# Moving the layer-norm shift to the Vector engine and the gate-input evacuation to the Scalar engine, with the FFN scale folded into the weights and the residual added by matmul

A Trainium2 kernel in raw Bass, reviewed for correctness before it was run.

## The reference

~~~python
import numpy as np
import jax
import jax.numpy as jnp
def _softmax(x, axis=-1):
    return jax.nn.softmax(x, axis=axis)
def _gelu(x):
    return jax.nn.gelu(x, approximate=True)
def _silu(x):
    return jax.nn.silu(x)
def _sigmoid(x):
    return jax.nn.sigmoid(x)
def _layernorm(x, axis=-1, eps=1e-05):
    m = jnp.mean(x, axis=axis, keepdims=True)
    v = jnp.var(x, axis=axis, keepdims=True)
    return (x - m) / jnp.sqrt(v + eps)
def _scatter_add(tgt, idx, src, axis=0):
    return tgt.at[idx].add(src)
def _segment_sum(src, seg, n):
    return jax.ops.segment_sum(src, seg, n)
kernel_name = 'mk_recurrent_d1_jaxref_r4_5c5fb3'
def setup_inputs(seed: int=0):
    np.random.seed(seed)
    _w = jnp.asarray
    def _L0_attn_setup():
        import jax, jax.numpy as jnp
        import numpy as np
        D_INNER, D_STATE, DT_RANK = (256, 16, 32)
        def _selective_scan(x, x_proj_w, dt_proj_w, dt_proj_b, A_log, Dp):
            A = -jnp.exp(A_log)
            dbc = jnp.einsum('bld,nd->bln', x, x_proj_w)
            delta, Bm, Cm = jnp.split(dbc, [DT_RANK, DT_RANK + D_STATE], axis=-1)
            delta = jax.nn.softplus(jnp.einsum('blr,dr->bld', delta, dt_proj_w) + dt_proj_b)
            deltaA = jnp.exp(delta[..., None] * A)
            BX = delta[..., None] * Bm[:, :, None, :] * x[..., None]
            def comb(e1, e2):
                a1, b1 = e1
                a2, b2 = e2
                return (a2 * a1, a2 * b1 + b2)
            _, hs = jax.lax.associative_scan(comb, (deltaA, BX), axis=1)
            y = jnp.einsum('blds,bls->bld', hs, Cm)
            return y + Dp * x
        key = jax.random.key(seed)
        ks = jax.random.split(key, 12)
        B, L = (4, 512)
        A_row = jnp.log(jnp.arange(1, D_STATE + 1, dtype=jnp.float32))
        A_log = jnp.tile(A_row[None, :], (D_INNER, 1))
        s = 0.02
        return {'x': jax.random.normal(ks[0], (B, L, D_INNER), jnp.float32), 'x_proj_w': jax.random.normal(ks[1], (DT_RANK + 2 * D_STATE, D_INNER), jnp.float32) * s, 'dt_proj_w': jax.random.normal(ks[2], (D_INNER, DT_RANK), jnp.float32) * DT_RANK ** (-0.5), 'dt_proj_b': jax.random.normal(ks[3], (D_INNER,), jnp.float32) * 0.1 - 4.0, 'A_log': A_log, 'D': jnp.ones((D_INNER,), jnp.float32), 'x_proj_b_w': jax.random.normal(ks[4], (DT_RANK + 2 * D_STATE, D_INNER), jnp.float32) * s, 'dt_proj_b_w': jax.random.normal(ks[5], (D_INNER, DT_RANK), jnp.float32) * DT_RANK ** (-0.5), 'dt_proj_b_b': jax.random.normal(ks[6], (D_INNER,), jnp.float32) * 0.1 - 4.0, 'A_b_log': A_log, 'D_b': jnp.ones((D_INNER,), jnp.float32)}
    _L0_attn_in = _L0_attn_setup()
    def _L0_ffn_setup():
        import jax, jax.numpy as jnp
        import numpy as np
        B, S, H = (8, 1024, 256)
        NAV = 128
        E = 8
        F = 2 * H
        key = jax.random.key(seed)
        ks = jax.random.split(key, 12)
        def w(k, shape, fan_in):
            return jax.random.normal(k, shape, dtype=jnp.float32) / np.sqrt(fan_in)
        return {'hidden_states': jax.random.normal(ks[0], (B, S, H), dtype=jnp.float32), 'Wp1': w(ks[1], (H, NAV), H), 'bp1': jnp.zeros((NAV,), jnp.float32), 'Wp2': w(ks[2], (NAV, E), NAV), 'bp2': jnp.zeros((E,), jnp.float32), 'W1': w(ks[3], (E, H, F), H), 'b1': jnp.zeros((E, F), jnp.float32), 'W2': w(ks[4], (E, F, H), F), 'b2': jnp.zeros((E, H), jnp.float32), 'Wo': w(ks[5], (H, H), H), 'bo': jnp.zeros((H,), jnp.float32)}
    _L0_ffn_in = _L0_ffn_setup()
    _d = {'L0_attn_x': _L0_attn_in['x'], 'L0_attn_x_proj_w': _L0_attn_in['x_proj_w'], 'L0_attn_dt_proj_w': _L0_attn_in['dt_proj_w'], 'L0_attn_dt_proj_b': _L0_attn_in['dt_proj_b'], 'L0_attn_A_log': _L0_attn_in['A_log'], 'L0_attn_D': _L0_attn_in['D'], 'L0_attn_x_proj_b_w': _L0_attn_in['x_proj_b_w'], 'L0_attn_dt_proj_b_w': _L0_attn_in['dt_proj_b_w'], 'L0_attn_dt_proj_b_b': _L0_attn_in['dt_proj_b_b'], 'L0_attn_A_b_log': _L0_attn_in['A_b_log'], 'L0_attn_D_b': _L0_attn_in['D_b'], 'L0_ffn_Wp1': _L0_ffn_in['Wp1'], 'L0_ffn_bp1': _L0_ffn_in['bp1'], 'L0_ffn_Wp2': _L0_ffn_in['Wp2'], 'L0_ffn_bp2': _L0_ffn_in['bp2'], 'L0_ffn_W1': _L0_ffn_in['W1'], 'L0_ffn_b1': _L0_ffn_in['b1'], 'L0_ffn_W2': _L0_ffn_in['W2'], 'L0_ffn_b2': _L0_ffn_in['b2'], 'L0_ffn_Wo': _L0_ffn_in['Wo'], 'L0_ffn_bo': _L0_ffn_in['bo']}
    _x0 = _d['L0_attn_x']
    _d['L0_attn_x'] = jax.random.normal(jax.random.fold_in(jax.random.key(seed), 1), (32, 512, 256), dtype=_x0.dtype)
    del _x0
    return _d
def reference(L0_attn_x, L0_attn_x_proj_w, L0_attn_dt_proj_w, L0_attn_dt_proj_b, L0_attn_A_log, L0_attn_D, L0_attn_x_proj_b_w, L0_attn_dt_proj_b_w, L0_attn_dt_proj_b_b, L0_attn_A_b_log, L0_attn_D_b, L0_ffn_Wp1, L0_ffn_bp1, L0_ffn_Wp2, L0_ffn_bp2, L0_ffn_W1, L0_ffn_b1, L0_ffn_W2, L0_ffn_b2, L0_ffn_Wo, L0_ffn_bo):
    def _L0_attn_ref(x, x_proj_w, dt_proj_w, dt_proj_b, A_log, D, x_proj_b_w, dt_proj_b_w, dt_proj_b_b, A_b_log, D_b):
        import jax, jax.numpy as jnp
        import numpy as np
        D_INNER, D_STATE, DT_RANK = (256, 16, 32)
        def _selective_scan(x, x_proj_w, dt_proj_w, dt_proj_b, A_log, Dp):
            A = -jnp.exp(A_log)
            dbc = jnp.einsum('bld,nd->bln', x, x_proj_w)
            delta, Bm, Cm = jnp.split(dbc, [DT_RANK, DT_RANK + D_STATE], axis=-1)
            delta = jax.nn.softplus(jnp.einsum('blr,dr->bld', delta, dt_proj_w) + dt_proj_b)
            deltaA = jnp.exp(delta[..., None] * A)
            BX = delta[..., None] * Bm[:, :, None, :] * x[..., None]
            def comb(e1, e2):
                a1, b1 = e1
                a2, b2 = e2
                return (a2 * a1, a2 * b1 + b2)
            _, hs = jax.lax.associative_scan(comb, (deltaA, BX), axis=1)
            y = jnp.einsum('blds,bls->bld', hs, Cm)
            return y + Dp * x
        y = _selective_scan(x, x_proj_w, dt_proj_w, dt_proj_b, A_log, D)
        xb = x[:, ::-1]
        yb = _selective_scan(xb, x_proj_b_w, dt_proj_b_w, dt_proj_b_b, A_b_log, D_b)
        return y + yb[:, ::-1]
    def _L0_ffn_ref(hidden_states, Wp1, bp1, Wp2, bp2, W1, b1, W2, b2, Wo, bo):
        import jax, jax.numpy as jnp
        import numpy as np
        B, S, H = (8, 1024, 256)
        NAV = 128
        E = 8
        F = 2 * H
        last = hidden_states[:, -1, :]
        logits = jax.nn.gelu(last @ Wp1 + bp1, approximate=False) @ Wp2 + bp2
        action_probs = jax.nn.softmax(logits, axis=-1)
        sel = jnp.argmax(action_probs, axis=-1)
        w1 = W1[sel]
        w2 = W2[sel]
        h = jax.nn.gelu(jnp.einsum('bsh,bhf->bsf', hidden_states, w1) + b1[sel][:, None, :], approximate=False)
        reasoned = jnp.einsum('bsf,bfh->bsh', h, w2) + b2[sel][:, None, :]
        out = reasoned @ Wo + bo
        return hidden_states + 0.3 * out
    x = L0_attn_x
    xn = _layernorm(x, axis=-1)
    s = _L0_attn_ref(xn, L0_attn_x_proj_w, L0_attn_dt_proj_w, L0_attn_dt_proj_b, L0_attn_A_log, L0_attn_D, L0_attn_x_proj_b_w, L0_attn_dt_proj_b_w, L0_attn_dt_proj_b_b, L0_attn_A_b_log, L0_attn_D_b)
    g = _silu(_L0_ffn_ref(xn, L0_ffn_Wp1, L0_ffn_bp1, L0_ffn_Wp2, L0_ffn_bp2, L0_ffn_W1, L0_ffn_b1, L0_ffn_W2, L0_ffn_b2, L0_ffn_Wo, L0_ffn_bo))
    x = x + s * g
    return x
_drawn_inputs = setup_inputs
def setup_inputs(seed=0):
    import zlib
    import numpy as np
    out = dict(_drawn_inputs(seed))
    spreads = {'L0_attn_D': (1.0, 0.2),
     'L0_attn_D_b': (1.0, 0.2),
     'L0_ffn_bp1': (0.0, 0.1),
     'L0_ffn_bp2': (0.0, 0.1),
     'L0_ffn_b1': (0.0, 0.774),
     'L0_ffn_b2': (0.0, 0.505),
     'L0_ffn_bo': (0.0, 0.496)}
    factors = {'L0_attn_x_proj_w': 8.0,
     'L0_attn_dt_proj_w': 8.0,
     'L0_attn_dt_proj_b': 8.0,
     'L0_attn_A_log': 8.0,
     'L0_attn_x_proj_b_w': 8.0,
     'L0_attn_dt_proj_b_w': 8.0,
     'L0_attn_dt_proj_b_b': 8.0,
     'L0_attn_A_b_log': 8.0}
    for name, (base, spread) in spreads.items():
        noise = np.random.default_rng([zlib.crc32(name.encode()), seed]).standard_normal(out[name].shape)
        drawn = base * np.exp(spread * noise) if base else spread * noise
        out[name] = jnp.asarray(drawn.astype(out[name].dtype))
    for name, factor in factors.items():
        out[name] = (out[name] * factor).astype(out[name].dtype)
    return out
~~~

## The kernel before

This version passed the check below.

Parts that the change does not touch are left out, as marked.

~~~python
import concourse.bass as bass
from concourse import mybir
from contextlib import ExitStack
def mamba_moe_block(nc, x, xw_f, dtw_f, dtb_f, alog_f, d_f, xw_b, dtw_b, dtb_b, alog_b, d_b,
                    wp1, bp1, wp2, bp2, w1, b1, w2, b2, wo, bo,
                    w2o_dram, bias_dram, b_dram, out):
    f32, bf16, u32 = mybir.dt.float32, mybir.dt.bfloat16, mybir.dt.uint32
    f32r = mybir.dt.float32r
    ALU, ACT = mybir.AluOpType, mybir.ActivationFunctionType
    NB, T, D = x.shape
    P = 128
    DT = D // P
    C = T // P
    N = alog_f.shape[1]
    R = dtw_f.shape[1]
    NE, _, F = w1.shape
    FT = F // P
    STEPS = 2 * N
    UNITS = 13
    RING = 4
    DSLOTS = 2
    HSLOTS = 4
    BRING, CRING, C_AHEAD = 6, 5, 3
    TSLOTS, XSLOTS = 3, 3
    MEAN, SCALE, SHIFT, NORM = 0, 1, 6, 6
    TRANS, XNT, PROJECT, HIGH, LOW = (6, 7), (8, 9), (8, 9), 11, 12
    B_TURN, B_COPY = 11, 13
    EXPAND, ABS = (14, 15, 24, 25), (16, 17, 26, 27)
    EXP, LN, SQUARE, RATIO = (18, 27), (19, 28), (20, 29), (21, 30)
    LOG1P, STEPSIZE, DX, CUT = (26, 36), (27, 39), (28, 43), (29, 44)
    DX_TURN, DX_COPY = (28, 29, 44, 45), (30, 31, 46, 47)
    FFN_IN, HIDDEN, GELU = (16, 16, 18, 18, 20, 20, 22, 22), (18, 20, 22, 24), 31
    FFN_OUT, GATE = (31, 31, 32, 32, 34, 34, 35, 35), (35, 38)
    FFN_OUT_FIRST, GATE_FIRST = (33, 33, 34, 34, 36, 36, 37, 37), (36, 38)
    Y_OUT, Y_RESIDUAL = 1, 4
    SKIP = {0: ((0, 0), (2, 0)), 1: ((0, 1), (1, 0), (1, 1), (2, 1)), 4: ((3, 0), (3, 1))}
    TURNED, SCALED_AT, TURN_LEAD = (5, 6, 8, 9, 11, 13, 14, 15, 22, 24, 26, 28, 29, 30), (1, 2, 3, 4, 5, 7, 9, 10, 17, 19, 21, 23, 24, 25), 3
    POOL_B = [s for s in range(STEPS) if s not in TURNED]
    POOL_C, C_LAG, ADD_LAG = (2, 4, 5, 7, 9, 10, 11, 12, 16, 18, 20, 22, 24, 26, 27), 4, 2
    ON_DVE = [s for s in range(STEPS) if s not in POOL_C]
    NT, NBX, ND, NPC = len(TURNED), len(POOL_B), len(ON_DVE), len(POOL_C)
    ADDED = [s for i in range(STEPS + ADD_LAG) for s in ((i - ADD_LAG,) if i - ADD_LAG in POOL_C else ()) + ((i,) if i in ON_DVE else ())]
    FIRST_TURNED = [next(i for i, s in enumerate(TURNED) if s >= g * N) for g in range(2)]
    NO_CARRY, LEAST_RATE = 1e20, 1e-16
    AHEAD, AHEAD_NEXT = {5: 8, 14: 22, 15: 24, 16: 26, 23: 28, 26: 29, 27: 30}, {29: 5}
    EPS = 1e-5
    LN_SCALE, LN_SHIFT = 0.6110144853591919, 0.6499999761581421
    SQ_SCALE, SQ_SHIFT = 0.19103506207466125, -1.1882922649383545
    RATIO_SCALE, RATIO_SHIFT = -0.547777533531189, -0.11567272990942001
    ctx = ExitStack()
    with ctx:
        def sb(name, shape, dt=f32):
            return ctx.enter_context(nc.sbuf_tensor(name, shape, dt))
        def pb2(name, shape):
            return ctx.enter_context(nc.psum_tensor(name, shape, f32))
        def sem(name):
            return ctx.enter_context(nc.semaphore(name))
# ... lines 58 to 93 left out
        pmax = sb("pmax", [NB, 8])
        pidx = sb("pidx", [NB, 8], u32)
        expert_row = sb("expert_row", [1, NB], u32)
        xin = sb("xin", [P, C, D])
        stats = sb("stats", [P, C, 6])
        mv = sb("mv", [P, C, 2])
        lnv = sb("lnv", [P, C])
        rs = sb("rs", [P, C])
        nvar = sb("nvar", [P, C])
        nmean = sb("nmean", [P, C])
        rsq = sb("rsq", [P, C])
        nwt = sb("nwt", [P, C])
        half_eps = sb("half_eps", [P, 1])
        shift = sb("shift", [P, C])
        xn = sb("xn", [P, C, D])
        xnT = sb("xnT", [P, 2, DT, T])
        high = sb("high", [P, T], f32r)
        low = sb("low", [P, T], f32r)
        dbc = sb("dbc", [P, 2, 2, T], f32r)
# ... lines 113 to 129 left out
        bx = sb("bx", [P, RING, DT, T])
        hs = sb("hs", [P, HSLOTS, DT, T])
        hc = sb("hc", [P, RING, DT, T])
        xres = sb("xres", [P, C, D])
        og = sb("og", [P, C, D])
        xw_raw, xl, xnl, wp1_sb = (decay_sb[:, 0, 0, 0:D], decay_sb[0:NB, 0, 0, D:2 * D], decay_sb[0:NB, 0, 1, 0:D],
                                   decay_sb[:, 0, 1, D:2 * D].rearrange("p (k m) -> p k m", k=DT))
        dtw_raw = decay_sb[:, 1, 0, :].rearrange("p (g k m) -> p g k m", g=2, k=DT)
        wo_sb = decay_sb[:, 1, 1, :].rearrange("p (k n) -> p k n", k=DT)
        bo_row, bias_rest, bias_rest2 = dxb[0:1, 0, 0, :], dxb[0:NE, 0, 1, :], dxb[0:NE, 0, 2, :]
        w2_in = (w2o_sb, xres)
        w2T_sb = [hc[:, a, :, :] for a in range(2)]
        w2T = [w2T_sb[a].rearrange("p a (j k f) -> p (a j) k f", k=DT, f=P) for a in range(2)]
        w2o_st = (og, zz)
        dps = [pb2("decay0", [P, DT, T]), pb2("decay1", [P, DT, T])]
        cps = pb2("c", [P, T])
        yps = pb2("y", [P, C, D])
        fps = pb2("front", [P, T])
        y_bank = [yps[:, 2 * h:2 * h + 2, :].rearrange("p c d -> p (c d)") for h in range(2)]
# ... lines 149 to 162 left out
        s_log1p, s_delta, s_dx = (sem(n) for n in ("log1p_done", "delta_done", "dx_done"))
        s_gelu, s_zz, s_gate = (sem(n) for n in ("gelu_done", "zz_done", "gate_done"))
        s_dbc, s_ratio = sem("dbc_moved"), sem("ratio_done")
        s_sqr = sem("newton_operands")
        s_nwt, s_xnwt = sem("newton_steps"), sem("router_newton_steps")
        s_wo, s_dsum = sem("wo_loaded"), sem("skip_weights_summed")
        s_w2, s_w2st = (sem("w2_loaded0"), sem("w2_loaded1")), (sem("w2o_stored0"), sem("w2o_stored1"))
        s_w2T, s_w2Tc, s_w2o, s_w2oc = (sem(n) for n in ("w2T_ready", "w2T_copied", "w2o_ready", "w2o_copied"))
        s_bias, s_biasc, s_biasst, s_b2T, s_dtz = (sem(n) for n in ("bias_ready", "bias_parts", "bias_stored", "b2T_loaded", "dtw_zeroed"))
        s_proj, s_bstored = sem("projected_copied"), sem("b_stored")
        s_bsb, s_bx = [sem(f"b_loaded{i}") for i in range(BRING)], sem("bx_done")
        s_decay, s_scan, s_cps, s_hc, s_red = (sem(n) for n in ("decay_done", "scan_done", "c_psum", "hc_done", "sum_states_done"))
        s_cut, s_diag, s_decay_sb = sem("delta_cut"), sem("skip_diagonal"), sem("decay_turned_done")
        s_csb, s_hcp = [sem(f"c_loaded{i}") for i in range(CRING)], sem("hc_pool_done")
        s_bturn, s_btok = sem("b_turned"), sem("b_tokens_copied")
        s_dxturn, s_dxT = sem("dx_turned"), sem("dx_tokens_copied")
        s_dxb, s_bxT = sem("dx_scaled"), sem("bx_turned")
        s_passed = sem("wait_passed")
        s_yg, s_out, s_store = sem("yg_done"), sem("out_done"), sem("stored")
# ... lines 182 to 350 left out
        def _(pool):
            nc.gpsimd.memset(dtw_raw[:, :, :, :], 0.0).then_inc(s_dtz, 1)
            nc.gpsimd.memset(ident[:, :], 0.0).then_inc(s_ident0, 1)
            nc.gpsimd.memset(ones_row[:, :], 1.0).then_inc(s_const, 1)
            nc.gpsimd.memset(eps[:, :], EPS).then_inc(s_const, 1)
            nc.gpsimd.memset(half_eps[:, :], -0.5 * EPS).then_inc(s_const, 1)
            nc.gpsimd.memset(sq_shift[:, :], SQ_SHIFT).then_inc(s_const, 1)
            nc.gpsimd.memset(ratio_shift[:, :], RATIO_SHIFT).then_inc(s_const, 1)
            nc.gpsimd.memset(ln_shift[:, :], LN_SHIFT).then_inc(s_const, 1)
            nc.gpsimd.memset(ones3[:, :], 1.0).then_inc(s_const, 1)
            pool.wait_ge(s_ident0, 1)
            nc.gpsimd.affine_select(out=ident[:, :], in_=ident[:, :], compare_op=ALU.not_equal, fill=1.0, base=0,
                                    pattern=[[-1, P]], channel_multiplier=1).then_inc(s_ident, 1)
            def step_x(row, par, g):
                pool.wait_ge(s_delta, row * 2 + g + 1)
                pool.wait_ge(s_xnT, row * 2 + 2)
                wait(pool, s_dxturn, (row - 1) * 2 * DT + g * DT + DT)
                nc.gpsimd.tensor_tensor(dx[:, g, :, :], delta[:, g * (1 + par), :, :], xnT[:, par, :, :], ALU.mult).then_inc(s_dx, 1)
            def cut(row, par, g):
                pool.wait_ge(s_dx, row * 2 + g + 1)
                later, edge = (1, 0) if g == 0 else (0, T - 1)
                nc.gpsimd.memset(delta[:, g * (1 + par), later, edge:edge + 1], NO_CARRY).then_inc(s_cut, 1)
            def log1p(row, g):
                pool.wait_ge(s_ratio, row * 2 + g + 1)
                nc.gpsimd.tensor_tensor(lg[:, :, :], lg[:, :, :], ex[:, g, :, :], ALU.mult).then_inc(s_log1p, 1)
            def step_size(row, par, g):
                pool.wait_ge(s_log1p, row * 2 + g + 1)
                pool.wait_ge(s_relu, row * 4 + 2 * g + 2)
                nc.gpsimd.tensor_tensor(delta[:, g * (1 + par), :, :], lg[:, :, :], delta[:, g * (1 + par), :, :], ALU.add).then_inc(s_delta, 1)
            def times_c(row, s):
                pool.wait_ge(s_scan, row * STEPS + s + 1)
                i = row * NPC + on_pool(s)
                pool.wait_ge(s_csb[i % CRING], i // CRING * 16 + 16)
                wait(pool, s_red, added_through(row, s - RING))
                nc.gpsimd.tensor_tensor(hc[:, s % RING, :, :], hs[:, s % HSLOTS, :, :],
                                        c_sb[:, i % CRING, :].unsqueeze(1).broadcast_to([P, DT, T]), ALU.mult).then_inc(s_hcp, 1)
            def times_b(row, s):
                g, i = s // N, row * NBX + on_bx(s)
                pool.wait_ge(s_bsb[i % BRING], i // BRING * 16 + 16)
                if s % N == 0:
                    pool.wait_ge(s_dx, row * 2 + g + 1)
                used = i - RING
                wait(pool, s_scan, used // NBX * STEPS + POOL_B[used % NBX] + 1)
                nc.gpsimd.tensor_tensor(bx[:, i % RING, :, :], dx[:, g, :, :],
                                        b_sb[:, i % BRING, :].unsqueeze(1).broadcast_to([P, DT, T]),
                                        ALU.mult).then_inc(s_bx, 1)
            def residual(row):
                pool.wait_ge(s_yg, row + 1)
                pool.wait_ge(s_xr, row * 16 + 16)
                nc.gpsimd.tensor_tensor(og[:, :, :], og[:, :, :], xres[:, :, :], ALU.add).then_inc(s_out, 1)
            def shift_of(row):
                wait_alone(pool, s_sqr, row * 3 + 3)
                wait(pool, s_xn, row * C)
                G = nc.gpsimd
                G.tensor_tensor(nwt[:, :], rsq[:, :], nvar[:, :], ALU.mult).then_inc(s_nwt, 1)
                wait_alone(pool, s_nwt, row * 3 + 1)
                G.tensor_scalar(nwt[:, :], nwt[:, :], 1.5, None, ALU.add).then_inc(s_nwt, 1)
                pool.wait_ge(s_nwt, row * 3 + 2)
                G.tensor_tensor(rs[:, :], nwt[:, :], rs[:, :], ALU.mult).then_inc(s_nwt, 1)
                pool.wait_ge(s_nwt, row * 3 + 3)
                G.tensor_tensor(shift[:, :], nmean[:, :], rs[:, :], ALU.mult).then_inc(s_shift, 1)
            def front(row, par, s):
                if s == SHIFT:
                    shift_of(row)
                if s in LOG1P:
                    log1p(row, LOG1P.index(s))
                if s in STEPSIZE:
                    step_size(row, par, STEPSIZE.index(s))
                if s in DX:
                    step_x(row, par, DX.index(s))
                if s in CUT:
                    cut(row, par, CUT.index(s))
            shift_of(0)
            log1p(0, 0)
            step_size(0, 0, 0)
            step_x(0, 0, 0)
            cut(0, 0, 0)
            def body(row, par, last):
                for s in range(STEPS):
                    if s in POOL_B:
                        times_b(row, s)
                    if s - C_LAG in POOL_C:
# ... lines 433 to 441 left out
        def _(act):
            A = nc.scalar.activation
            exp_ln = "natural_log_exp_and_others"
            act.preload_act_table_set(exp_ln)
            def normalise_scale(row):
                act.wait_ge(s_mv, row * C + C)
                wait(act, s_shift, row)
                A(lnv[:, :], mv[:, :, 1], ACT.Ln, bias=eps[:, :]).then_inc(s_ln, 1)
                A(nvar[:, :], mv[:, :, 1], ACT.Identity, scale=-0.5, bias=half_eps[:, :]).then_inc(s_sqr, 1)
                A(nmean[:, :], mv[:, :, 0], ACT.Identity, scale=-1.0).then_inc(s_sqr, 1)
                act.wait_ge(s_ln, row + 1)
                A(rs[:, :], lnv[:, :], ACT.Exp, scale=-0.5).then_inc(s_rs, 1)
                act.wait_ge(s_rs, row + 1)
                A(rsq[:, :], rs[:, :], ACT.Square).then_inc(s_sqr, 1)
            def normalise(row):
                act.wait_ge(s_shift, row + 1)
                wait(act, s_zz, row * 2)
                for c in range(C):
                    A(xn[:, c, :], xin[:, c, :], ACT.Identity, scale=rs[:, c:c + 1], bias=shift[:, c:c + 1]).then_inc(s_xn, 1)
            def copy_xnT(row, par, k):
                act.wait_ge(s_pf, row * UNITS + k + 1)
                if k == 0:
                    wait(act, s_red, (row - 1) * STEPS)
                    wait(act, s_dx, (row - 1) * 2)
                A(xnT[:, par, k, :], fps[:, :], ACT.Copy).then_inc(s_xnT, 1)
            def high_part(row):
                act.wait_ge(s_pf, row * UNITS + 3)
                wait(act, s_dbc, row * 64)
                A(high[:, :], fps[:, :], ACT.Copy).then_inc(s_hi, 1)
                wait(act, s_bstored, row * 32)
                A(projected[:, :], fps[:, :], ACT.Copy).then_inc(s_proj, 1)
            def copy_btok(row, par):
                act.wait_ge(s_bturn, row + 1)
                A(btok[:, par, :, :, :], fps[:, :].rearrange("p (c g r) -> p c g r", c=C, g=2)[:, :, :, R:R + N],
                  ACT.Copy).then_inc(s_btok, 1)
            def copy_dxT(row, i):
                g, half = i // 2, i % 2
                act.wait_ge(s_dxturn, row * 4 + i + 1)
                A(dxT[:, g, 2 * half:2 * half + 2, :], fps[:, :].rearrange("p (c d) -> p c d", c=2), ACT.Copy).then_inc(s_dxT, 1)
            def scale_dx(row, par, i):
                g, n = TURNED[i] // N, TURNED[i] % N
# ... lines 483 to 487 left out
                for c in range(C):
                    A(dxb[:, (row * NT + i) % XSLOTS, c, :], dxT[:, g, c, :], ACT.Copy, scale=btok[:, par, c, g, n:n + 1]).then_inc(s_dxb, 1)
            def absolute(row, par, q):
                g, k = q // DT, q % DT
                act.wait_ge(s_pf, row * UNITS + 4 + q + (g * FT if row else 0))
                wait(act, s_log1p, (row - 1) * 2 + g + 1)
                bank = fps
# ... lines 495 to 499 left out
            def exp_abs(row, g):
                act.wait_ge(s_abs, row * 4 + 2 * g + 2)
                A(ex[:, g, :, :], ex[:, g, :, :], ACT.Exp, scale=-1.0).then_inc(s_ex, 1)
            def log_one_plus(row, g):
                act.wait_ge(s_ex, row * 2 + g + 1)
                wait(act, s_delta, row * 2 + g)
                A(lg[:, :, :], ex[:, g, :, :], ACT.Ln, scale=LN_SCALE, bias=ln_shift[:, :]).then_inc(s_lg, 1)
            def square(row, g):
                act.wait_ge(s_lg, row * 2 + g + 1)
                A(lg[:, :, :], lg[:, :, :], ACT.Square, scale=SQ_SCALE, bias=sq_shift[:, :]).then_inc(s_sq, 1)
            def ratio(row, g):
                act.wait_ge(s_sq, row * 2 + g + 1)
                A(lg[:, :, :], lg[:, :, :], ACT.Square, scale=RATIO_SCALE, bias=ratio_shift[:, :]).then_inc(s_ratio, 1)
            def hidden(row, j):
                act.wait_ge(s_pf, row * UNITS + 6 + j + (0 if row else 2))
                if j == 0:
                    act.wait_ge(s_w1, row * 32 + 32)
                A(hT[:, j, :], fps[:, :], ACT.Identity, bias=b1_sb[:, j:j + 1]).then_inc(s_hid, 1)
            def gelu(row):
                act.wait_ge(s_hid, row * FT + FT)
                A(hT[:, :, :], hT[:, :, :], ACT.Gelu).then_inc(s_gelu, 1)
            def silu(row):
                act.wait_ge(s_zz, row * 2 + 2)
                A(zz[:, :, :], zz[:, :, :], ACT.Silu).then_inc(s_gate, 1)
            def drain(row, par, s):
                if s in XNT:
                    copy_xnT(row, par, XNT.index(s))
                if s == HIGH:
                    high_part(row)
                if s == B_COPY:
                    copy_btok(row, par)
                if s in DX_COPY:
                    copy_dxT(row, DX_COPY.index(s))
                if s in ABS:
                    absolute(row, par, ABS.index(s))
                if s in HIDDEN:
                    hidden(row, HIDDEN.index(s))
            def front(row, par, s):
                if s == SCALE:
                    normalise_scale(row)
                if s == NORM:
                    normalise(row)
                if s in EXP:
                    exp_abs(row, EXP.index(s))
                if s in SQUARE:
                    square(row, SQUARE.index(s))
                if s in RATIO:
                    ratio(row, RATIO.index(s))
                if s in LN:
                    log_one_plus(row, LN.index(s))
                if s == GELU:
                    gelu(row)
            def copy_w2o(e, h):
                a = e % 2
                if h == 0:
                    wait(act, s_w2st[a], e // 2 * 16)
                act.wait_ge(s_w2o, 2 * e + h + 1)
                A(w2o_st[a][:, 2 * h:2 * h + 2, :], w2o_ps[a][h][:, :].rearrange("p (j d) -> p j d", j=2),
                  ACT.Copy).then_inc(s_w2oc, 1)
            def decay_of(row, par, s, to, k):
                g, n = s // N, s % N
                return A(to[:, k, :], delta[:, g * (1 + par), k, :], ACT.Exp, scale=rate[:, g, k, n:n + 1])
            def make_decay(row, par, s):
                act.wait_ge(s_cut, row * 2 + s // N + 1)
                if s in TURNED:
                    i = row * NT + TURNED.index(s)
                    used = i - TSLOTS
                    wait(act, s_scan, used // NT * STEPS + TURNED[used % NT] + 1)
# ... lines 568 to 579 left out
            act.wait_ge(s_ra, 1)
            A(xl_rs[:, :], xl_ln[:, :], ACT.Exp, scale=-0.5).then_inc(s_ra, 1)
            act.wait_ge(s_rv, 3)
            A(xnl[:, :], xl[:, :], ACT.Identity, scale=xl_rs[:, :], bias=xl_shift[:, :]).then_inc(s_ra, 1)
            copy_w2o(0, 0)
            copy_w2o(0, 1)
# ... lines 586 to 601 left out
            act.wait_ge(s_rv, 6)
            A(lexp[:, :], router_ps[0:NB, 384:384 + NE], ACT.Exp, bias=lneg[:, :], accum_out=lsum[:, :]).then_inc(s_ra, 1)
            exp_abs(0, 0)
            absolute(0, 0, 2)
# ... lines 606 to 623 left out
            act.wait_ge(s_rate, 1)
            act.wait_ge(s_w2oc, 2 * NE - 2)
            make_decay(0, 0, 0)
            hidden(0, 3)
# ... lines 628 to 630 left out
            copy_w2o(7, 1)
            act.wait_ge(s_w2oc, 2 * NE)
            make_decay(0, 0, 1)
            copy_dxT(0, 0)
# ... lines 635 to 659 left out
                        act.preload_act_table_set(exp_ln)
            rows(body)(act)
        @block.vector
        def _(dve):
            V = nc.vector
            dve.wait_ge(s_ident, 1)
            V.tensor_tensor(selector[:, :], ident[:, R:64], ident[:, 64 + R:P], ALU.add).then_inc(s_sel, 1)
            def mean_variance(row):
                dve.wait_ge(s_x, row * 16 + 16)
                wait(dve, s_shift, row)
                for c in range(C):
                    V.bn_stats(stats[:, c, :], xin[:, c, :]).then_inc(s_bn, 1)
                wait_alone(dve, s_bn, row * C + C)
                for c in range(C):
                    V.bn_aggr(mv[:, c, :], stats[:, c, :]).then_inc(s_mv, 1)
            def low_part(row):
                dve.wait_ge(s_proj, row + 1)
                V.tensor_tensor(low[:, :], fps[:, :], high[:, :], ALU.subtract).then_inc(s_lo, 1)
            def gate_input(row, v):
                dve.wait_ge(s_pf, row * UNITS + 12 + v)
                if v == 0:
                    wait(dve, s_yg, row)
                V.scalar_tensor_tensor(zz[:, 2 * v:2 * v + 2, :], fps[:, :].rearrange("p (c d) -> p c d", c=2), 0.3,
                                       xn[:, 2 * v:2 * v + 2, :], ALU.mult, ALU.add).then_inc(s_zz, 1)
            def front(row, par, s):
                if s == MEAN:
                    mean_variance(row)
                if s == LOW:
                    low_part(row)
                at = GATE if row else GATE_FIRST
                if s in at:
                    gate_input(row, at.index(s))
            def output(row):
                dve.wait_ge(s_red, row * STEPS + STEPS)
                dve.wait_ge(s_gate, row + 1)
                wait(dve, s_store, row * 16)
                V.tensor_tensor(og[:, :, :], yps[:, :, :], zz[:, :, :], ALU.mult).then_inc(s_yg, 1)
            def times_c(row, s):
                dve.wait_ge(s_scan, row * STEPS + s + 1)
                dve.wait_ge(s_cps, row * ND + on_dve(s) + 1)
                wait(dve, s_red, added_through(row, s - RING))
                V.tensor_tensor(hc[:, s % RING, :, :], hs[:, s % HSLOTS, :, :],
                                cps[:, :].unsqueeze(1).broadcast_to([P, DT, T]), ALU.mult).then_inc(s_hc, 1)
            def scan(row, s):
                g, n = s // N, s % N
# ... lines 705 to 716 left out
                if used % STEPS in POOL_C:
                    wait(dve, s_hcp, (row if used >= 0 else row - 1) * NPC + on_pool(used % STEPS) + 1)
                else:
                    wait(dve, s_hc, (row if used >= 0 else row - 1) * ND + on_dve(used % STEPS) + 1)
                V.tensor_tensor_scan(hs[:, s % HSLOTS, :, :].rearrange("p k t -> p (k t)")[:, u],
                                     factor.rearrange("p k t -> p (k t)")[:, u],
                                     data.rearrange("p k t -> p (k t)")[:, u], 0.0,
                                     ALU.mult, ALU.add).then_inc(s_scan, 1)
            def copy_w2T(e):
                for h in range(2):
                    dve.wait_ge(s_w2T, 2 * e + h + 1)
                    V.tensor_copy(w2T_sb[e % 2][:, h, :], w2T_ps[h]).then_inc(s_w2Tc, 1)
            mean_variance(0)
            dve.wait_ge(s_xwT, 1)
            V.tensor_copy(wx[:, :, :], wx_ps[:, 0:2 * P].rearrange("p (k m) -> p k m", k=DT)).then_inc(s_wev, 1)
            dtw_sum = dtw_ps[:, :].rearrange("r (g k m) -> r g k m", g=2, k=DT)
            dve.wait_ge(s_dtwT, 1)
            V.tensor_copy(dtw_high[:, :, :, :], dtw_sum).then_inc(s_wev, 1)
            dve.wait_ge(s_wev, 2)
            V.tensor_tensor(dtw_low[:, :, :, :], dtw_sum, dtw_high[:, :, :, :], ALU.subtract).then_inc(s_wev, 1)
            copy_w2T(0)
            dve.wait_ge(s_xl, 16)
            V.bn_stats(xl_stats[:, :], xl[:, :]).then_inc(s_rv, 1)
            dve.wait_ge(s_rv, 1)
            V.bn_aggr(xl_mv[:, :], xl_stats[:, :]).then_inc(s_rv, 1)
            dve.wait_ge(s_ra, 2)
            V.scalar_tensor_tensor(xl_nwt[:, 0:1], xl_mv[:, 1:2], EPS, xl_rs[:, :], ALU.add, ALU.mult).then_inc(s_xnwt, 1)
            dve.wait_ge(s_xnwt, 1)
            V.scalar_tensor_tensor(xl_nwt[:, 1:2], xl_nwt[:, 0:1], -0.5, xl_rs[:, :], ALU.mult, ALU.mult).then_inc(s_xnwt, 1)
            dve.wait_ge(s_xnwt, 2)
            V.scalar_tensor_tensor(xl_rs[:, :], xl_nwt[:, 1:2], 1.5, xl_rs[:, :], ALU.add, ALU.mult).then_inc(s_xnwt, 1)
            dve.wait_ge(s_xnwt, 3)
            V.scalar_tensor_tensor(xl_shift[:, :], xl_mv[:, 0:1], -1.0, xl_rs[:, :], ALU.mult, ALU.mult).then_inc(s_rv, 1)
            copy_w2T(1)
            dve.wait_ge(s_rp, 1)
# ... lines 752 to 755 left out
            V.tensor_scalar(rate[:, :, :, :].rearrange("p a k n -> p (a k n)"), rate[:, :, :, :].rearrange("p a k n -> p (a k n)"),
                            -1.0, -LEAST_RATE, ALU.mult, ALU.min).then_inc(s_rate, 1)
            V.tensor_tensor(dsum[:, :], dskip[:, 0, :], dskip[:, 1, :], ALU.add).then_inc(s_dsum, 1)
            dve.wait_ge(s_dsum, 1)
            for k in range(DT):
                V.tensor_scalar(dskip_diag[:, k, :], ident[:, :], dsum[:, k:k + 1], None, ALU.mult).then_inc(s_diag, 1)
            dve.wait_ge(s_rp, 3)
            V.max(lmax[:, :], router_ps[0:NB, 384:384 + NE]).then_inc(s_rv, 1)
            dve.wait_ge(s_rv, 5)
            V.tensor_scalar(lneg[:, :], lmax[:, 0:1], -1.0, None, ALU.mult).then_inc(s_rv, 1)
            copy_w2T(3)
            dve.wait_ge(s_ra, 5)
            V.reciprocal(lrec[:, :], lsum[:, :]).then_inc(s_rv, 1)
            dve.wait_ge(s_rv, 7)
            V.tensor_scalar(probs[:, :], lexp[:, :], lrec[:, 0:1], None, ALU.mult).then_inc(s_rv, 1)
            dve.wait_ge(s_rv, 8)
            V.max(pmax[:, :], probs[:, :]).then_inc(s_rv, 1)
            dve.wait_ge(s_rv, 9)
            V.max_index(pidx[:, :], pmax[:, :], probs[:, :]).then_inc(s_rv, 1)
            dve.wait_ge(s_bias, 1)
            bias_sum = bias_ps[0:NE, 0:D]
            V.tensor_copy(bias_part[:, 0, :], bias_sum).then_inc(s_biasc, 1)
            dve.wait_ge(s_biasc, 1)
            V.tensor_tensor(bias_rest[:, :], bias_sum, bias_part[:, 0, :], ALU.subtract).then_inc(s_biasc, 1)
            dve.wait_ge(s_biasc, 2)
            V.tensor_copy(bias_part[:, 1, :], bias_rest[:, :]).then_inc(s_biasc, 1)
            dve.wait_ge(s_biasc, 3)
            V.tensor_tensor(bias_rest2[:, :], bias_rest[:, :], bias_part[:, 1, :], ALU.subtract).then_inc(s_biasc, 1)
            dve.wait_ge(s_biasc, 4)
            V.tensor_copy(bias_part[:, 2, :], bias_rest2[:, :]).then_inc(s_biasc, 1)
            for e in range(4, NE):
                copy_w2T(e)
            def body(row, par, last):
# ... lines 789 to 803 left out
        def _(pe):
            M = nc.tensor.matmul
            def transpose_xn(row, k):
                if k == 0:
                    wait(pe, s_zz, row * 2)
                    pe.wait_ge(s_xn, row * C + C)
                else:
                    pe.wait_ge(s_xnT, row * 2 + k)
                for c in range(C):
                    ins = nc.tensor.transpose(fps[:, c * P:(c + 1) * P], xn[:, c, k * P:(k + 1) * P], ident[:, :])
                ins.then_inc(s_pf, 1)
            def project(row, par, k):
                if k == 0:
                    pe.wait_ge(s_xnT, row * 2 + 2)
                ins = M(fps[:, :], wx[:, k, :], xnT[:, par, k, :], start=(k == 0), stop=(k == DT - 1))
                if k == DT - 1:
                    ins.then_inc(s_pf, 1)
            def turn_b(row):
                pe.wait_ge(s_lo, row + 1)
                pe.wait_ge(s_proj, row + 1)
                for c in range(C):
                    ins = nc.tensor.transpose(fps[:, c * P:(c + 1) * P], projected[:, c * P:(c + 1) * P], ident[:, :])
                ins.then_inc(s_bturn, 1)
            def turn_dx(row, i, last):
                g, half = i // 2, i % 2
                if half:
                    pe.wait_ge(s_dxT, row * 4 + i)
                else:
# ... lines 832 to 835 left out
                    elif last:
                        pe.wait_ge(s_zz, row * 2 + 2)
                    else:
                        pe.wait_ge(s_btok, row + 2)
                    pe.wait_ge(s_dx, row * 2 + g + 1)
                for c in range(2):
                    for k in range(DT):
                        at = c * D + k * P
                        ins = nc.tensor.transpose(fps[:, at:at + P], dx[:, g, k, (2 * half + c) * P:(2 * half + c + 1) * P], ident[:, :])
                ins.then_inc(s_dxturn, 1)
            def expand_delta(row, par, q):
                g, k = q // DT, q % DT
# ... lines 848 to 856 left out
                M(fps[:, :], dtw_high[:, g, k, :], dbc[:, par, g, :], start=True, stop=False)
                M(fps[:, :], dtw_low[:, g, k, :], dbc[:, par, g, :], start=False, stop=True).then_inc(s_pf, 1)
            def ffn_in(row, par, j, k):
                if k == 0:
                    if j == 0:
                        pe.wait_ge(s_relu, row * 4 + (2 if row else 4))
                        pe.wait_ge(s_w1, row * 32 + 32)
                    else:
                        pe.wait_ge(s_hid, row * FT + j)
                ins = M(fps[:, :], w1_sb[:, k, j * P:(j + 1) * P], xnT[:, par, k, :], start=(k == 0), stop=(k == DT - 1))
                if k == DT - 1:
                    ins.then_inc(s_pf, 1)
            def ffn_out(row, part):
                v, h, half = part // 4, part // 2 % 2, part % 2
                c, to = 2 * v + h, fps[:, h * D:(h + 1) * D]
                if part % 4 == 0:
                    if v == 0:
                        pe.wait_ge(s_dxT, row * 4 + 2)
                        pe.wait_ge(s_gelu, row + 1)
                        pe.wait_ge(s_w, row * 32 + 32)
                    else:
                        pe.wait_ge(s_zz, row * 2 + 1)
                for j in range(half * 2, half * 2 + 2):
                    M(to, hT[:, j, c * P:(c + 1) * P], w2o_sb[:, j, :], start=(j == 0), stop=False)
                if half:
                    ins = M(to, ones3[:, :], bias3[:, :], start=False, stop=True)
                    if h:
                        ins.then_inc(s_pf, 1)
            def front(row, par, s, last=False):
                if s in TRANS:
                    transpose_xn(row, TRANS.index(s))
                if s in PROJECT:
                    project(row, par, PROJECT.index(s))
                if s == B_TURN:
                    turn_b(row)
# ... lines 892 to 901 left out
            def turn_bx(row, i):
# ... lines 903 to 905 left out
                for k in range(DT):
                    for c in range(C):
                        ins = nc.tensor.transpose(dps[s % DSLOTS][:, k, c * P:(c + 1) * P],
                                                  dxb[:, (row * NT + i) % XSLOTS, c, k * P:(k + 1) * P], ident[:, :])
                ins.then_inc(s_bxT, 1)
            def broadcast_c(row, par, s):
                wait(pe, s_hc, row * ND + on_dve(s))
                g, n = s // N, s % N
                M(cps[:, :], selector[:, N + n:N + n + 1].broadcast_to([P, P]), dbc[:, par, g, :], start=True, stop=True).then_inc(s_cps, 1)
            def skip_term(row, par, s):
                if s == 0:
                    wait(pe, s_yg, row)
                for c, k in SKIP[s]:
                    M(yps[:, c, k * P:(k + 1) * P], xnT[:, par, k, c * P:(c + 1) * P], dskip_diag[:, k, :],
                      start=(c % 2 == 0 and k == 0), stop=False, skip_group_check=True)
            def add_state(row, s):
# ... lines 922 to 925 left out
                for c in range(C):
                    for k in range(DT):
                        ins = M(yps[:, c, k * P:(k + 1) * P], hc[:, s % RING, k, c * P:(c + 1) * P], ident[:, :],
                                start=False, stop=(s == ADDED[-1]), is_transpose=True, skip_group_check=True)
                ins.then_inc(s_red, 1)
            def turn_w2(e):
                pe.wait_ge(s_w2[e % 2], e // 2 * 16 + 16)
# ... lines 933 to 1043 left out
_INS = ["L0_attn_x", "L0_attn_x_proj_w", "L0_attn_dt_proj_w", "L0_attn_dt_proj_b", "L0_attn_A_log", "L0_attn_D",
# ... lines 1045 to 1047 left out
def kernel(**inputs):
# ... lines 1049 to 1053 left out
    for name in _INS:
        a = _np.ascontiguousarray(inputs[name])
        arrays[f"in_{name}_dram"] = a
        args.append(nc.dram_tensor(f"in_{name}_dram", a.shape, mybir.dt.from_np(a.dtype), kind="ExternalInput").ap())
    ne, f, d = inputs["L0_ffn_W2"].shape
    w2o = nc.dram_tensor("w2o_scratch", (ne, f, d), mybir.dt.float32, kind="Internal").ap()
    bias = nc.dram_tensor("bias_scratch", (ne, 3, d), mybir.dt.bfloat16, kind="Internal").ap()
    b = nc.dram_tensor("b_scratch", (2, 2, 2 * inputs["L0_attn_A_log"].shape[1], inputs["L0_attn_x"].shape[1]), mybir.dt.float32, kind="Internal").ap()
    out = nc.dram_tensor("out_0_dram", inputs["L0_attn_x"].shape, mybir.dt.float32, kind="ExternalOutput").ap()
# ... lines 1063 to 1066 left out
~~~

## The change

The change rebalances the engines. The Newton step and the shift of the layer norm move from GpSimd to three Vector instructions, run at step 3 instead of 6. The factor 0.3 is folded once into the combined W2·Wo weights and their bias. The normalised input is accumulated in PSUM through an identity matmul, so the gate input becomes a plain ScalarE copy out of `fps` rather than a Vector multiply-add.

~~~diff
--- before.py
+++ after.py
@@ -21,9 +21,9 @@
     DSLOTS = 2
     HSLOTS = 4
     BRING, CRING, C_AHEAD = 6, 5, 3
     TSLOTS, XSLOTS = 3, 3
-    MEAN, SCALE, SHIFT, NORM = 0, 1, 6, 6
+    MEAN, SCALE, SHIFT, NORM = 0, 1, 3, 6
     TRANS, XNT, PROJECT, HIGH, LOW = (6, 7), (8, 9), (8, 9), 11, 12
     B_TURN, B_COPY = 11, 13
     EXPAND, ABS = (14, 15, 24, 25), (16, 17, 26, 27)
     EXP, LN, SQUARE, RATIO = (18, 27), (19, 28), (20, 29), (21, 30)
@@ -42,9 +42,9 @@
     ADDED = [s for i in range(STEPS + ADD_LAG) for s in ((i - ADD_LAG,) if i - ADD_LAG in POOL_C else ()) + ((i,) if i in ON_DVE else ())]
     FIRST_TURNED = [next(i for i, s in enumerate(TURNED) if s >= g * N) for g in range(2)]
     NO_CARRY, LEAST_RATE = 1e20, 1e-16
     AHEAD, AHEAD_NEXT = {5: 8, 14: 22, 15: 24, 16: 26, 23: 28, 26: 29, 27: 30}, {29: 5}
-    EPS = 1e-5
+    EPS, FFN_SCALE = 1e-5, 0.3
     LN_SCALE, LN_SHIFT = 0.6110144853591919, 0.6499999761581421
     SQ_SCALE, SQ_SHIFT = 0.19103506207466125, -1.1882922649383545
     RATIO_SCALE, RATIO_SHIFT = -0.547777533531189, -0.11567272990942001
     ctx = ExitStack()
@@ -99,9 +99,8 @@
         mv = sb("mv", [P, C, 2])
         lnv = sb("lnv", [P, C])
         rs = sb("rs", [P, C])
         nvar = sb("nvar", [P, C])
-        nmean = sb("nmean", [P, C])
         rsq = sb("rsq", [P, C])
         nwt = sb("nwt", [P, C])
         half_eps = sb("half_eps", [P, 1])
         shift = sb("shift", [P, C])
@@ -135,9 +134,9 @@
         xw_raw, xl, xnl, wp1_sb = (decay_sb[:, 0, 0, 0:D], decay_sb[0:NB, 0, 0, D:2 * D], decay_sb[0:NB, 0, 1, 0:D],
                                    decay_sb[:, 0, 1, D:2 * D].rearrange("p (k m) -> p k m", k=DT))
         dtw_raw = decay_sb[:, 1, 0, :].rearrange("p (g k m) -> p g k m", g=2, k=DT)
         wo_sb = decay_sb[:, 1, 1, :].rearrange("p (k n) -> p k n", k=DT)
-        bo_row, bias_rest, bias_rest2 = dxb[0:1, 0, 0, :], dxb[0:NE, 0, 1, :], dxb[0:NE, 0, 2, :]
+        bo_row, bias_rest, bias_rest2, bias_sum = dxb[0:1, 0, 0, :], dxb[0:NE, 0, 1, :], dxb[0:NE, 0, 2, :], dxb[0:NE, 0, 3, :]
         w2_in = (w2o_sb, xres)
         w2T_sb = [hc[:, a, :, :] for a in range(2)]
         w2T = [w2T_sb[a].rearrange("p a (j k f) -> p (a j) k f", k=DT, f=P) for a in range(2)]
         w2o_st = (og, zz)
@@ -168,8 +167,9 @@
         s_wo, s_dsum = sem("wo_loaded"), sem("skip_weights_summed")
         s_w2, s_w2st = (sem("w2_loaded0"), sem("w2_loaded1")), (sem("w2o_stored0"), sem("w2o_stored1"))
         s_w2T, s_w2Tc, s_w2o, s_w2oc = (sem(n) for n in ("w2T_ready", "w2T_copied", "w2o_ready", "w2o_copied"))
         s_bias, s_biasc, s_biasst, s_b2T, s_dtz = (sem(n) for n in ("bias_ready", "bias_parts", "bias_stored", "b2T_loaded", "dtw_zeroed"))
+        s_biass = sem("bias_scaled")
         s_proj, s_bstored = sem("projected_copied"), sem("b_stored")
         s_bsb, s_bx = [sem(f"b_loaded{i}") for i in range(BRING)], sem("bx_done")
         s_decay, s_scan, s_cps, s_hc, s_red = (sem(n) for n in ("decay_done", "scan_done", "c_psum", "hc_done", "sum_states_done"))
         s_cut, s_diag, s_decay_sb = sem("delta_cut"), sem("skip_diagonal"), sem("decay_turned_done")
@@ -397,31 +397,17 @@
             def residual(row):
                 pool.wait_ge(s_yg, row + 1)
                 pool.wait_ge(s_xr, row * 16 + 16)
                 nc.gpsimd.tensor_tensor(og[:, :, :], og[:, :, :], xres[:, :, :], ALU.add).then_inc(s_out, 1)
-            def shift_of(row):
-                wait_alone(pool, s_sqr, row * 3 + 3)
-                wait(pool, s_xn, row * C)
-                G = nc.gpsimd
-                G.tensor_tensor(nwt[:, :], rsq[:, :], nvar[:, :], ALU.mult).then_inc(s_nwt, 1)
-                wait_alone(pool, s_nwt, row * 3 + 1)
-                G.tensor_scalar(nwt[:, :], nwt[:, :], 1.5, None, ALU.add).then_inc(s_nwt, 1)
-                pool.wait_ge(s_nwt, row * 3 + 2)
-                G.tensor_tensor(rs[:, :], nwt[:, :], rs[:, :], ALU.mult).then_inc(s_nwt, 1)
-                pool.wait_ge(s_nwt, row * 3 + 3)
-                G.tensor_tensor(shift[:, :], nmean[:, :], rs[:, :], ALU.mult).then_inc(s_shift, 1)
             def front(row, par, s):
-                if s == SHIFT:
-                    shift_of(row)
                 if s in LOG1P:
                     log1p(row, LOG1P.index(s))
                 if s in STEPSIZE:
                     step_size(row, par, STEPSIZE.index(s))
                 if s in DX:
                     step_x(row, par, DX.index(s))
                 if s in CUT:
                     cut(row, par, CUT.index(s))
-            shift_of(0)
             log1p(0, 0)
             step_size(0, 0, 0)
             step_x(0, 0, 0)
             cut(0, 0, 0)
@@ -447,9 +433,8 @@
                 act.wait_ge(s_mv, row * C + C)
                 wait(act, s_shift, row)
                 A(lnv[:, :], mv[:, :, 1], ACT.Ln, bias=eps[:, :]).then_inc(s_ln, 1)
                 A(nvar[:, :], mv[:, :, 1], ACT.Identity, scale=-0.5, bias=half_eps[:, :]).then_inc(s_sqr, 1)
-                A(nmean[:, :], mv[:, :, 0], ACT.Identity, scale=-1.0).then_inc(s_sqr, 1)
                 act.wait_ge(s_ln, row + 1)
                 A(rs[:, :], lnv[:, :], ACT.Exp, scale=-0.5).then_inc(s_rs, 1)
                 act.wait_ge(s_rs, row + 1)
                 A(rsq[:, :], rs[:, :], ACT.Square).then_inc(s_sqr, 1)
@@ -514,8 +499,13 @@
                 act.wait_ge(s_pf, row * UNITS + 6 + j + (0 if row else 2))
                 if j == 0:
                     act.wait_ge(s_w1, row * 32 + 32)
                 A(hT[:, j, :], fps[:, :], ACT.Identity, bias=b1_sb[:, j:j + 1]).then_inc(s_hid, 1)
+            def gate_input(row, v):
+                act.wait_ge(s_pf, row * UNITS + 12 + v)
+                if v == 0:
+                    wait(act, s_yg, row)
+                A(zz[:, 2 * v:2 * v + 2, :], fps[:, :].rearrange("p (c d) -> p c d", c=2), ACT.Copy).then_inc(s_zz, 1)
             def gelu(row):
                 act.wait_ge(s_hid, row * FT + FT)
                 A(hT[:, :, :], hT[:, :, :], ACT.Gelu).then_inc(s_gelu, 1)
             def silu(row):
@@ -533,8 +523,11 @@
                 if s in ABS:
                     absolute(row, par, ABS.index(s))
                 if s in HIDDEN:
                     hidden(row, HIDDEN.index(s))
+                at = GATE if row else GATE_FIRST
+                if s in at:
+                    gate_input(row, at.index(s))
             def front(row, par, s):
                 if s == SCALE:
                     normalise_scale(row)
                 if s == NORM:
@@ -554,9 +547,9 @@
                 if h == 0:
                     wait(act, s_w2st[a], e // 2 * 16)
                 act.wait_ge(s_w2o, 2 * e + h + 1)
                 A(w2o_st[a][:, 2 * h:2 * h + 2, :], w2o_ps[a][h][:, :].rearrange("p (j d) -> p j d", j=2),
-                  ACT.Copy).then_inc(s_w2oc, 1)
+                  ACT.Copy, scale=FFN_SCALE).then_inc(s_w2oc, 1)
             def decay_of(row, par, s, to, k):
                 g, n = s // N, s % N
                 return A(to[:, k, :], delta[:, g * (1 + par), k, :], ACT.Exp, scale=rate[:, g, k, n:n + 1])
             def make_decay(row, par, s):
@@ -665,31 +658,31 @@
             dve.wait_ge(s_ident, 1)
             V.tensor_tensor(selector[:, :], ident[:, R:64], ident[:, 64 + R:P], ALU.add).then_inc(s_sel, 1)
             def mean_variance(row):
                 dve.wait_ge(s_x, row * 16 + 16)
-                wait(dve, s_shift, row)
                 for c in range(C):
                     V.bn_stats(stats[:, c, :], xin[:, c, :]).then_inc(s_bn, 1)
                 wait_alone(dve, s_bn, row * C + C)
                 for c in range(C):
                     V.bn_aggr(mv[:, c, :], stats[:, c, :]).then_inc(s_mv, 1)
+            def shift_of(row):
+                dve.wait_ge(s_sqr, row * 2 + 2)
+                wait(dve, s_xn, row * C)
+                V.tensor_tensor(nwt[:, :], rsq[:, :], nvar[:, :], ALU.mult).then_inc(s_nwt, 1)
+                dve.wait_ge(s_nwt, row * 2 + 1)
+                V.scalar_tensor_tensor(rs[:, :], nwt[:, :], 1.5, rs[:, :], ALU.add, ALU.mult).then_inc(s_nwt, 1)
+                dve.wait_ge(s_nwt, row * 2 + 2)
+                V.scalar_tensor_tensor(shift[:, :], mv[:, :, 0], -1.0, rs[:, :], ALU.mult, ALU.mult).then_inc(s_shift, 1)
             def low_part(row):
                 dve.wait_ge(s_proj, row + 1)
                 V.tensor_tensor(low[:, :], fps[:, :], high[:, :], ALU.subtract).then_inc(s_lo, 1)
-            def gate_input(row, v):
-                dve.wait_ge(s_pf, row * UNITS + 12 + v)
-                if v == 0:
-                    wait(dve, s_yg, row)
-                V.scalar_tensor_tensor(zz[:, 2 * v:2 * v + 2, :], fps[:, :].rearrange("p (c d) -> p c d", c=2), 0.3,
-                                       xn[:, 2 * v:2 * v + 2, :], ALU.mult, ALU.add).then_inc(s_zz, 1)
             def front(row, par, s):
                 if s == MEAN:
                     mean_variance(row)
+                if s == SHIFT:
+                    shift_of(row)
                 if s == LOW:
                     low_part(row)
-                at = GATE if row else GATE_FIRST
-                if s in at:
-                    gate_input(row, at.index(s))
             def output(row):
                 dve.wait_ge(s_red, row * STEPS + STEPS)
                 dve.wait_ge(s_gate, row + 1)
                 wait(dve, s_store, row * 16)
@@ -727,8 +720,9 @@
                     dve.wait_ge(s_w2T, 2 * e + h + 1)
                     V.tensor_copy(w2T_sb[e % 2][:, h, :], w2T_ps[h]).then_inc(s_w2Tc, 1)
             mean_variance(0)
             dve.wait_ge(s_xwT, 1)
+            shift_of(0)
             V.tensor_copy(wx[:, :, :], wx_ps[:, 0:2 * P].rearrange("p (k m) -> p k m", k=DT)).then_inc(s_wev, 1)
             dtw_sum = dtw_ps[:, :].rearrange("r (g k m) -> r g k m", g=2, k=DT)
             dve.wait_ge(s_dtwT, 1)
             V.tensor_copy(dtw_high[:, :, :, :], dtw_sum).then_inc(s_wev, 1)
@@ -772,12 +766,13 @@
             V.max(pmax[:, :], probs[:, :]).then_inc(s_rv, 1)
             dve.wait_ge(s_rv, 9)
             V.max_index(pidx[:, :], pmax[:, :], probs[:, :]).then_inc(s_rv, 1)
             dve.wait_ge(s_bias, 1)
-            bias_sum = bias_ps[0:NE, 0:D]
+            V.tensor_scalar(bias_sum, bias_ps[0:NE, 0:D], FFN_SCALE, None, ALU.mult).then_inc(s_biass, 1)
+            dve.wait_ge(s_biass, 1)
             V.tensor_copy(bias_part[:, 0, :], bias_sum).then_inc(s_biasc, 1)
             dve.wait_ge(s_biasc, 1)
-            V.tensor_tensor(bias_rest[:, :], bias_sum, bias_part[:, 0, :], ALU.subtract).then_inc(s_biasc, 1)
+            V.tensor_tensor(bias_rest[:, :], bias_sum[:, :], bias_part[:, 0, :], ALU.subtract).then_inc(s_biasc, 1)
             dve.wait_ge(s_biasc, 2)
             V.tensor_copy(bias_part[:, 1, :], bias_rest[:, :]).then_inc(s_biasc, 1)
             dve.wait_ge(s_biasc, 3)
             V.tensor_tensor(bias_rest2[:, :], bias_rest[:, :], bias_part[:, 1, :], ALU.subtract).then_inc(s_biasc, 1)
@@ -878,9 +873,10 @@
                         pe.wait_ge(s_zz, row * 2 + 1)
                 for j in range(half * 2, half * 2 + 2):
                     M(to, hT[:, j, c * P:(c + 1) * P], w2o_sb[:, j, :], start=(j == 0), stop=False)
                 if half:
-                    ins = M(to, ones3[:, :], bias3[:, :], start=False, stop=True)
+                    M(to, ones3[:, :], bias3[:, :], start=False, stop=False)
+                    ins = M(to, ident[:, :], xn[:, c, :], start=False, stop=True)
                     if h:
                         ins.then_inc(s_pf, 1)
             def front(row, par, s, last=False):
                 if s in TRANS:
~~~

## The check

The check is the build for the chip, then a run in the instruction-level simulator with its race detector on. The run must end, and the outputs must be finite and agree with the reference within bounds. The ways it can end:

A. it passes
B. a data race: two accesses to the same memory (SBUF, PSUM or DRAM) that nothing orders, a PSUM bank conflict among them
C. a semaphore race: a wait that different increments can meet, or an increment or clear that is not ordered with a wait and can change what the wait sees
D. deadlock or hang: instructions wait on each other for ever, whether the build finds the cycle, the simulator stops, or the run times out
E. NaN or inf turns up in an output or on the way
F. wrong values: finite, but they differ from the reference by more than the check allows
G. a read of memory that was never written or still holds another tile's data, or an access out of bounds
H. the build refuses the kernel: no space, an operand or instruction that the hardware rules do not allow, or a check of the builder such as low-precision accumulation
I. the chip stops the program with an error

## The review, before the run

**Step order on ScalarE (least trusted).** `normalise(row+1)` runs at `NORM = 6` and waits for `s_zz` at `(row+1)*2`. ScalarE itself now makes the last of those increments, in `gate_input(row, 1)` at step 38, which is step 6 of the same body. If `front` ran before `drain`, the engine would wait on itself.
- The body is not shown, but the constants settle the order within one row. `ABS[3] = 27` sits in `drain` and `EXP[1] = 27` in `front`. `exp_abs` waits for `s_abs` at `row*4+4`, which needs that `absolute`. The passing version therefore drains before `front`.
- It remains to assume that the older row's drain also precedes the newer row's `front`.

**PE against ScalarE.** For row > 0, ffn_out part 4 (PE step 2) waits for `s_zz` at `row*2+1`, from ScalarE step 3.
- That copy needs the ffn_out half finished at PE step 0, and `s_yg` from `output`, due at step 1 by `Y_OUT`.
- ScalarE's earlier decays appear to need scans only through 2. The old Vector gate at step 3 already required that progress.
- In row 0 the second half ends at PE step 5 and is read at ScalarE step 6. `scale_dx` at steps 4 and 5 needs `turn_bx` from about PE steps 2 and 3. No cycle found.

**Setup order.** Vector now blocks in `shift_of(0)` before the router statistics and `copy_w2T(0)`. ScalarE must therefore run `normalise_scale(0)` before its router logarithm and `copy_w2o(0, 0)`. PE must likewise raise `s_xwT` before it needs `s_xn`. Those lines are hidden, but `mean_variance(0)` leads the Vector setup, so this order is the natural one.

**Layer-norm buffers.**
- `s_sqr` gets two increments per row after `nmean` goes, and the wait is `row*2+2`. `s_nwt` gets two per row, waited at +1 and +2.
- `mean_variance` lost its `s_shift` wait. The preceding `shift_of` on the same engine waited for both `s_sqr` increments. The Ln read of `mv` precedes them through `s_ln` and `s_rs`, so overwriting `mv` is ordered.
- The new Vector read of `mv[:, :, 0]` is followed by `s_shift`, then ScalarE, and back through `s_proj` before the next `bn_aggr`.
- Against Vector's writes, `rs` and `shift` are protected from the previous row's readers by `wait(dve, s_xn, row * C)`. `nvar`, `rsq` and `rs` are protected by ScalarE's `wait(act, s_shift, row)`.
- The arithmetic holds: nwt = -0.5(var+eps)·rs², then (nwt+1.5)·rs, then -mean·rs.

**`xn`, `fps`, `zz`.**
- PE saw `s_xn` in `transpose_xn`. Its last read of `xn` precedes `s_pf`, which precedes the copy, `s_zz` and the next `normalise`.
- Every later PE use of `fps` still waits on the same `s_zz` counts.
- `zz` is rewritten only after `s_yg`. Its setup use as a DMA source is ordered through the weight reload, `s_w` and `s_pf`.

**Accumulation.** `start` is only on j = 0, and `stop` moved to the identity matmul. The skill's PSUM page says a `first_mm` clears bits over the whole bank, not data. The h = 0 half is already complete when h = 1 starts, so it survives. `ident.T @ xn[:, c, :]` gives token rows matching `hT[:, j, c * P:(c + 1) * P]`. 256 fp32 columns fit the bank.

**Scaling.** `w2o` and the bias each get 0.3 once, and nothing scales again later. `bias_sum` uses `dxb` slot 0, index 3 of C = 4, beside the existing `bias_rest`. Its reads finish before `s_biasc` reaches 3, earlier than the `bias_rest2` reads in the same slot. Any guard that protects those protects it too. `s_biass` orders its write before its read.

**Build.** ScalarE Copy with a scale, Vector reads of one PSUM input, and in-place `scalar_tensor_tensor` all have precedents in this kernel. GpSimd touches no PSUM.

A 0.83, B 0.04, C 0.01, D 0.07, E 0.01, F 0.02, G 0.01, H 0.01, I 0.00

Forecast: A

## The result

The version passed the check. It also gave the right result on a Trainium2 chip.

## Which parts matter

Each of these was run through the same check:

- the change without its part at lines 731 to 882 (from `V.tensor_copy(wx[:, :, :], wx_ps[:, 0:2 * P].rearrange("p (k m) -> p k`) of the kernel before: deadlocked ("DeadlockException: Deadlock detected! / simulate(): machine quiescent with 38 timeline(s) still parked — deadlock: /   core 0 I-19316: parked on SemWait { wait: SyncWait { sync_type: semaphore, id: 113, ant_name: Some("router_act"), wait_mode: sem_ge_imm, wait_value: Some(2), wait_reg: None }, receive_overhead_ns: 7 }")

## Why

The version passed, and one run with a part left out points to the line that carries the start-up.

**The first shift.** GpSimd no longer calls `shift_of(0)`. The only remaining source of row 0's `s_shift` is the Vector call placed before `V.tensor_copy(wx[:, :, :], ...)`. The left-out part spans that call, the bias scaling and the identity matmul. Of these three, only the call makes increments that code outside the left-out part waits for and that nothing else makes, so its absence accounts for the deadlock.

The report shows a wait for 2 on `router_act`. The only printed wait of that form is Vector's `dve.wait_ge(s_ra, 2)`; the line that names `s_ra` is left out. In Vector's code this wait comes after the place of `shift_of(0)`. The second increment belongs to ScalarE's `A(xl_rs[:, :], xl_ln[:, :], ACT.Exp, ...)`. ScalarE evidently stops before it, most likely in `normalise(0)` at `act.wait_ge(s_shift, row + 1)`. The position of that call is left out.

If so, calling `shift_of(0)` after `dve.wait_ge(s_ra, 2)` would close a cycle: Vector waits for ScalarE's router step, and ScalarE waits for the shift (not run).

**Counts.** With `nmean` gone, `s_sqr` rises by two per row and the wait is `row * 2 + 2`. Keeping the old `row * 3 + 3` would ask for 3 in row 0 when only 2 arrive, a hang (not run). `s_nwt` also rises by two per row, with waits at `row * 2 + 1` and `row * 2 + 2`. These waits matter even on one engine: the Trainium skill's page "VectorE: DVE Perf Modes" says program order does not make a same-engine read after write safe.

**Reuse of layer-norm buffers.** `mean_variance` could drop its `s_shift` wait for two reasons: for ScalarE's reads of `mv`, `shift_of` now runs on Vector, which waits for `s_sqr` there itself; for Vector's own new read of `mv[:, :, 0]`, `s_shift` goes to ScalarE and comes back through `s_proj` before the next `bn_aggr`. ScalarE's `mv` readers finish before the `s_sqr` count that the previous `shift_of` waited for. `wait(dve, s_xn, row * C)` keeps Vector from overwriting `rs` and `shift` until the previous row's `normalise` is done. `wait(act, s_shift, row)` protects `rs`, `rsq` and `nvar` the other way.

**Accumulation in `fps`.** Each half runs its two `hT` pairs, then bias, then `M(to, ident[:, :], xn[:, c, :], start=False, stop=True)`, before the next half's `start`. By the skill's page "PSUM — Partial Sum Buffer", that `start` clears the whole bank's written bits but not its data. Had the identity matmuls been gathered after both halves, the first half's would have found its bits cleared and overwritten its sum (not run).

**Gate input.** ScalarE now raises `s_zz` in `drain` and waits for `row * 2` of it in `normalise`. The passing run shows this order does not close on itself. A call order with `normalise` of the next row ahead of the second copy would hang ScalarE on itself (not run).

**Scale.** 0.3 is applied once to the combined weights (`scale=FFN_SCALE`) and once to `bias_sum`, while the residual enters unscaled. Scaling only one of the two would give wrong values (not run).

**Not settled.** The left-out part bundles three edits, and its run stops at the first fault. It says nothing of the bias scaling or the identity matmul taken alone. The loop bodies and many setup lines are left out.

## On a chip

Nothing is left open about this version's result on the one chip run, since it was right there too. The skill's page "PSUM — Partial Sum Buffer" says that a bank shared by two engines without order is not arbitrated on the chip and raises an error; here the printed `s_pf` and `s_zz` waits order PE's writes to `fps` against ScalarE's gate copies. That further chip runs behave the same is shown by nothing.

## The review in hindsight

The forecast was right, and the steps that decided it hold: the recount of `s_sqr` and `s_nwt` to two per row, the chain that replaces the dropped `s_shift` wait in `mean_variance`, and the step-27 argument that `drain` precedes `front` on ScalarE.

The review named the step order on ScalarE as the place of least trust. The run with a part left out bears on the setup instead: it shows that the first shift call is needed, not that its place was wrong. The review treated the setup order third and closed it with "so this order is the natural one". That paragraph asked what Vector's `shift_of(0)` needs from ScalarE and PE. It did not ask the opposite question: which engine needs row 0's `s_shift`, and whether Vector reaches the call before it waits on that engine. The printed `dve.wait_ge(s_ra, 2)` and `act.wait_ge(s_shift, row + 1)` were enough to raise that question, though the position of `normalise(0)` is left out. This did not affect the letter.

## What to carry to other kernels

When a producer moves from one engine to another, move its first call in the setup code as well as the one in the loop, since the run without that first call, and without two other edits, deadlocked at a wait that appears to be in the setup. Place that first call ahead of any wait of its new engine for an increment that another engine makes only after it has waited for the call's result. Recount every semaphore whose number of increments per trip changed, and keep the waits between dependent instructions on one Vector queue. When a term is added to a PSUM sum, add it before another group's start flag falls in the same bank and quadrants.
